# A change to a kernel

A Trainium2 kernel in Tile for eight cores. Each change is traced through the code before it is run; then its result is given, and at the end why.

## The inputs

From the reference program:

~~~python
kernel_name = 'mk_recurrent_d1_jaxref_r8_4da4af'
~~~

The reference program's inputs, by name, type and shape, before any split over the cores:

~~~text
L0_attn_x: bfloat16 [8, 512, 128]
L0_attn_Wkqv: bfloat16 [4, 128, 384]
L0_attn_Wm1: bfloat16 [4, 128, 256]
L0_attn_bm1: bfloat16 [4, 256]
L0_attn_Wm2: bfloat16 [4, 128, 128]
L0_attn_bm2: bfloat16 [4, 128]
L0_attn_gn_g: bfloat16 [4, 128]
L0_attn_gn_b: bfloat16 [4, 128]
L0_attn_Wf1: bfloat16 [4, 128, 256]
L0_attn_bf1: bfloat16 [4, 256]
L0_attn_Wf2: bfloat16 [4, 256, 128]
L0_attn_bf2: bfloat16 [4, 128]
L0_attn_ln_g: bfloat16 [4, 128]
L0_attn_ln_b: bfloat16 [4, 128]
L0_ffn_gate_w: bfloat16 [128, 8]
L0_ffn_w1: bfloat16 [8, 128, 512]
L0_ffn_b1: bfloat16 [8, 512]
L0_ffn_w2: bfloat16 [8, 512, 128]
L0_ffn_b2: bfloat16 [8, 128]
~~~

## The kernel

This version passes the check below.

~~~python
import numpy as np
import ml_dtypes
import concourse.bass as bass
import concourse.tile as tile
from concourse import mybir
from contextlib import ExitStack
BF = mybir.dt.bfloat16
FH = mybir.dt.float16
F32 = mybir.dt.float32
AF = mybir.ActivationFunctionType
OP = mybir.AluOpType
AX = mybir.AxisListType
L, S, D, NT, E = 4, 512, 128, 4, 8
ZS = 1.0 / 256.0
PS = 1.0 / 256.0
def input_shard_spec():
    return {"L0_attn_x": (("core_a", "core_b", "hbm"), None, None)}
def kernel(tc: tile.TileContext, ins: dict, outs: list) -> None:
    nc = tc.nc
    out = outs[0]
    V, A, P, T = nc.vector, nc.scalar, nc.gpsimd, nc.tensor
    eye = np.eye(128, dtype=np.float32)
    one = np.ones((128, 128), np.float32)
    tok = np.arange(512, dtype=np.float32).reshape(4, 128).T
    rn_np = (1.0 + np.sqrt(tok)) * np.sqrt(128.0) * ZS
    desc_np = np.tile(np.arange(8, 0, -1, dtype=np.float32)[None, :], (128, 4))
    cf_np = np.concatenate([rn_np, np.full((128, 4), -0.5), np.full((128, 4), 1e-5), desc_np], 1).astype(np.float32)
    blob = np.concatenate(
        [
            eye.astype(ml_dtypes.bfloat16).view(np.uint16),
            eye.astype(np.float16).view(np.uint16),
            (np.triu(one) * ZS).astype(np.float16).view(np.uint16),
            np.ascontiguousarray(cf_np).view(np.uint16),
        ],
        1,
    )
    c_d = nc.inline_tensor(np.ascontiguousarray(blob).view(np.float32), name="c_d")
    EPSM = float(1e-5 * PS * PS)
    with ExitStack() as es:
        cp = es.enter_context(tc.sbuf_pool(name="const", bufs=1))
        wk = es.enter_context(tc.sbuf_pool(name="work", bufs=2))
        sm = es.enter_context(tc.sbuf_pool(name="small", bufs=4))
        dr = es.enter_context(tc.tile_pool(name="dr", bufs=1, space=bass.MemoryType.DRAM))
        ps = es.enter_context(tc.psum_pool(name="ps", bufs=4))
        pz = es.enter_context(tc.psum_pool(name="pz", bufs=1))
        pm = es.enter_context(tc.psum_pool(name="pm", bufs=3))
        def pst(shape, dt=F32, name="c"):
            return ps.tile(shape, dt, tag="c", name=name)
        def pmt(shape, dt=F32, name="m"):
            return pm.tile(shape, dt, tag="m", name=name)
        misc = pz.tile([128, 256], F32, name="misc")
        X = cp.tile([128, 4, 128], BF, name="X")
        x_d = ins["L0_attn_x"][0]
        nc.sync.dma_start(out=X[:], in_=x_d.rearrange("(t p) d -> p t d", p=128))
        cst = cp.tile([128, blob.shape[1] // 2], F32, name="cst")
        nc.sync.dma_start(out=cst[:], in_=c_d[:])
        wkqv = [cp.tile([128, n, 384], BF, name=f"wkqv{n}") for n in (1, L - 1)]
        wm1 = [cp.tile([128, n, 256], BF, name=f"wm1{n}") for n in (1, L - 1)]
        wkqv_d = ins["L0_attn_Wkqv"].rearrange("l d f -> d l f")
        wm1_d = ins["L0_attn_Wm1"].rearrange("l d f -> d l f")
        nc.sync.dma_start(out=wkqv[0][:], in_=wkqv_d[:, 0:1, :])
        nc.sync.dma_start(out=wm1[0][:], in_=wm1_d[:, 0:1, :])
        R = cp.tile([128, 128], BF, name="R")
        rows, NR = {}, 40
        names = ["L0_attn_gn_g", "L0_attn_gn_b", "L0_attn_bf2", "L0_attn_ln_g", "L0_attn_ln_b", "L0_attn_bm2"]
        def param_rows(nms, eng):
            for nm in nms:
                r = 8 + 4 * names.index(nm)
                eng.dma_start(out=R[r : r + 4, :], in_=ins[nm][:, :])
                rows[nm] = r
        param_rows(names[3:], nc.sync)
        nc.sync.dma_start(out=R[32:40, :], in_=ins["L0_attn_bf1"].rearrange("l (h d) -> (l h) d", d=128))
        gw = cp.tile([128, 8], BF, name="gw")
        nc.sync.dma_start(out=gw[:], in_=ins["L0_ffn_gate_w"][:, :])
        XP = cp.tile([128, 4, 128], BF, name="XP")
        nc.sync.dma_start(out=XP[:], in_=x_d.rearrange("(p k) d -> p k d", k=4))
        wm2 = cp.tile([128, L, 128], BF, name="wm2")
        nc.sync.dma_start(out=wm2[:], in_=ins["L0_attn_Wm2"].rearrange("l d f -> d l f"))
        wf1 = cp.tile([128, L, 256], BF, name="wf1")
        nc.sync.dma_start(out=wf1[:], in_=ins["L0_attn_Wf1"].rearrange("l d f -> d l f"))
        wf2 = cp.tile([128, L, 2, 128], BF, name="wf2")
        nc.sync.dma_start(out=wf2[:], in_=ins["L0_attn_Wf2"].rearrange("l (h p) d -> p l h d", p=128))
        lgB = cp.tile([128, L, 128], BF, name="lgB")
        nc.sync.dma_start(out=lgB[:], in_=ins["L0_attn_ln_g"][:, :].partition_broadcast(128))
        lbB = cp.tile([128, L, 128], BF, name="lbB")
        nc.sync.dma_start(out=lbB[:], in_=ins["L0_attn_ln_b"][:, :].partition_broadcast(128))
        nc.sync.dma_start(out=wkqv[1][:], in_=wkqv_d[:, 1:L, :])
        nc.sync.dma_start(out=wm1[1][:], in_=wm1_d[:, 1:L, :])
        w1 = cp.tile([128, E, 128, 4], BF, name="w1")
        nc.sync.dma_start(out=w1[:].rearrange("p e f c -> p e (f c)"), in_=ins["L0_ffn_w1"].rearrange("e d f -> d e f"))
        w2 = cp.tile([128, E, 4, 128], BF, name="w2")
        nc.sync.dma_start(out=w2[:].rearrange("p e c d -> p e (c d)"), in_=ins["L0_ffn_w2"].rearrange("e (p c) d -> p e (c d)", p=128))
        b1r = cp.tile([8, 128, 4], BF, name="b1r")
        b2r = cp.tile([8, 128], BF, name="b2r")
        nc.sync.dma_start(out=b1r[:].rearrange("e f c -> e (f c)"), in_=ins["L0_ffn_b1"][:, :])
        nc.sync.dma_start(out=b2r[:], in_=ins["L0_ffn_b2"][:, :])
        identb = cst[:, 0:64].bitcast(BF)
        ident, upper = cst[:, 64:128].bitcast(FH), cst[:, 128:192].bitcast(FH)
        cf = cst[:, 192:236]
        rn, nhalf, epst = cf[:, 0:4], cf[:, 4:8], cf[:, 8:12]
        desc = cf[:, 12:44].rearrange("p (t e) -> p t e", e=8)
        onesb = cp.tile([128, 128], BF, name="onesb")
        invN = cp.tile([128, 128], BF, name="invN")
        inv128 = cp.tile([128, 128], BF, name="inv128")
        cent = cp.tile([128, 128], FH, name="cent")
        ones1_t = cp.tile([1, 256], FH, name="ones1")
        epsc_t = cp.tile([1, 1], FH, name="epsc")
        ones1, epsc = ones1_t[:], epsc_t[:]
        first = len(nc.cur_bb.bb.instructions)
        es.enter_context(nc.allow_low_precision(reason="rounded for the ones matmul either way"))
        wide = cp.tile([128, 256], BF, name="wide")
        V.memset(wide[:], 0.0)
        V.memset(epsc, float(np.sqrt(128 * 1e-5)))
        warm = cp.tile([1, 1], FH, name="warm")
        A.activation(out=warm[:], in_=epsc, func=AF.Gelu)
        V.memset(ones1, 1.0)
        V.memset(onesb[:], 1.0)
        V.memset(invN[:], 1.0 / 65536.0)
        V.memset(inv128[:], 1.0 / 128.0)
        P.dma_start(out=R[0:8, :], in_=ins["L0_attn_bm1"].rearrange("l (h d) -> (l h) d", d=128))
        param_rows(names[:3], P)
        def rsqrt(dst, src, n):
            P.tensor_tensor(out=dst, in0=src, in1=nhalf[:, 0:n], op=OP.pow)
        jobs, clock, banks = [], [0], [0, 0]
        class Job:
            def __init__(self, stages, deps=(), rel=None):
                self.stages, self.deps, self.rel = stages, list(deps), rel
                self.at, self.last, self.eng = 0, -1, None
                jobs.append(self)
            def step(self, budget):
                eng, cost, fn = self.stages[self.at][:3]
                need = self.stages[self.at][3:]
                if budget is None:
                    for d in need:
                        while d.at < len(d.stages):
                            d.step(None)
                else:
                    if any(d.at < len(d.stages) or d.last == clock[0] for d in need):
                        return False
                    if budget.get(eng, 0) < 0.5 * cost:
                        return False
                    if self.at and self.eng != eng and self.last == clock[0]:
                        return False
                    if not self.at:
                        if any(d.at < len(d.stages) or d.last == clock[0] for d in self.deps):
                            return False
                        if self.rel is not None and banks[0] >= 3:
                            return False
                    budget[eng] -= cost
                if not self.at and self.rel is not None:
                    banks[0] += 1
                fn()
                if self.at == self.rel:
                    if budget is None:
                        banks[0] -= 1
                    else:
                        banks[1] += 1
                self.last, self.eng = clock[0], eng
                self.at += 1
                return True
        def fill(keep=True, **budget):
            clock[0] += 1
            banks[:] = [banks[0] - banks[1], 0]
            for jb in list(jobs):
                while jb.at < len(jb.stages) and jb.step(budget):
                    pass
                if jb.at == len(jb.stages):
                    jobs.remove(jb)
            if keep:
                pulse(int(budget.get("T", 0) / 0.107))
        def force(jb):
            while jb.at < len(jb.stages):
                while not jb.at and jb.rel is not None and banks[0] - banks[1] >= 3:
                    o = next(o for o in jobs if o.rel is not None and 0 < o.at <= o.rel)
                    o.step(None)
                jb.step(None)
        def flush():
            while jobs:
                fill(T=9, V=9, A=9, P=9, keep=False)
        def pulse(n):
            for _ in range(n):
                T.matmul(misc[:, 0:256], lhsT=wide[:, 0:128], rhs=wide[:], start=True, stop=True)
        PT = cp.tile([128, 40], F32, name="PT")
        bmA = cp.tile([128, L], F32, name="bmA")
        bmG = cp.tile([128, L], F32, name="bmG")
        bmS = cp.tile([128, L], F32, name="bmS")
        ngn = cp.tile([128, L], F32, name="ngn")
        gbm = cp.tile([128, L], F32, name="gbm")
        def params():
            pt_ps = pmt([128, 64], BF, "pt_ps")
            T.transpose(pt_ps[:, 0:NR], R[0:NR, :], identb[0:NR, 0:NR])
            V.tensor_copy(out=PT[:, 0:NR], in_=pt_ps[:, 0:NR])
        def params2():
            V.tensor_scalar(out=bmG[:], in0=PT[:, 1:8:2], scalar1=0.5, scalar2=None, op0=OP.mult)
            V.tensor_scalar(out=bmA[:], in0=PT[:, 0:8:2], scalar1=PS, scalar2=None, op0=OP.mult)
        def params3():
            g = PT[:, rows["L0_attn_gn_g"] : rows["L0_attn_gn_g"] + 4]
            V.tensor_scalar(out=bmS[:], in0=PT[:, rows["L0_attn_bm2"] : rows["L0_attn_bm2"] + 4], scalar1=PS, scalar2=None, op0=OP.mult)
            V.tensor_scalar(out=ngn[:], in0=g, scalar1=-1.0, scalar2=None, op0=OP.mult)
            V.tensor_tensor(out=gbm[:], in0=g, in1=bmS[:], op=OP.mult)
        def par(nm, i):
            return PT[:, rows[nm] + i : rows[nm] + i + 1]
        AT, W1f, W2h, Wbar, Wf2c, bfr, gbb, b2c = ([None] * L for _ in range(8))
        tmp = {}
        def prep_a(l):
            def t(i):
                def f():
                    if i == 0:
                        tmp["tpw", l] = pmt([128, 3, 128], BF, "tpw")
                    T.transpose(tmp["tpw", l][:, i, :], wkqv[l > 0][:, max(l - 1, 0), i * 128 : (i + 1) * 128], identb)
                return f
            def ev():
                tmp["wT", l] = wk.tile([128, 3, 128], BF, name="wT")
                A.activation(out=tmp["wT", l][:], in_=tmp["tpw", l][:], func=AF.Copy)
            def f1():
                tmp["fold", l] = pmt([128, 384], F32, "fold")
                wT = tmp["wT", l]
                T.matmul(tmp["fold", l][:, 0:128], lhsT=wT[:, 1, :], rhs=wT[:, 0, :], start=True, stop=True)
            def f2():
                T.matmul(tmp["fold", l][:, 128:384], lhsT=tmp["wT", l][:, 2, :], rhs=wm1[l > 0][:, max(l - 1, 0), :], start=True, stop=True)
            def ev2():
                fw = cp.tile([128, 384], FH, name=f"fw{l}")
                A.activation(out=fw[:], in_=tmp["fold", l][:], func=AF.Copy)
                AT[l], W1f[l] = fw[:, 0:128], fw[:, 128:384]
            return [("T", 0.1, t(0)), ("T", 0.1, t(1)), ("T", 0.1, t(2)), ("A", 0.37, ev), ("T", 0.1, f1), ("T", 0.2, f2), ("A", 0.37, ev2)]
        def prep_b1(l):
            def h2_():
                h2 = W2h[l] = cp.tile([128, 128], BF, name=f"w2h{l}")
                ws = tmp["ws", l] = cp.tile([128, 1], F32, name=f"ws{l}")
                A.activation(out=h2[:], in_=wm2[:, l, :], func=AF.Copy, scale=0.5, accum_out=ws[:])
            def wb_():
                wb = Wbar[l] = cp.tile([128, 128], BF, name=f"wb{l}")
                A.activation(out=wb[:], in_=invN[:], func=AF.Copy, scale=tmp["ws", l][:])
            return [("A", 0.25, h2_), ("A", 0.25, wb_)]
        def prep_c(l):
            def cc_():
                cc = b2c[l] = cp.tile([128, 2], BF, name=f"b2c{l}")
                V.tensor_copy(out=cc[:, 0:1], in_=par("L0_attn_bf2", l))
                V.tensor_scalar(out=cc[:, 1:2], in0=par("L0_attn_bm2", l), scalar1=PS, scalar2=None, op0=OP.mult)
                g = gbb[l] = cp.tile([128, 1], F32, name=f"gbb{l}")
                V.tensor_tensor(out=g[:], in0=par("L0_attn_gn_b", l), in1=par("L0_attn_bf2", l), op=OP.add)
            def bp_():
                tmp["bp", l] = pmt([128, 2], F32, "bp")
                for h in range(2):
                    T.matmul(tmp["bp", l][:, h : h + 1], lhsT=wf1[:, l, h * 128 : h * 128 + 128], rhs=b2c[l][:, 0:1], start=True, stop=True)
            def br_():
                br = bfr[l] = cp.tile([128, 2], F32, name=f"bfr{l}")
                V.tensor_tensor(out=br[:], in0=PT[:, 32 + 2 * l : 34 + 2 * l], in1=tmp["bp", l][:], op=OP.subtract)
            return [("V", 0.2, cc_), ("T", 0.1, bp_), ("V", 0.07, br_)]
        def prep_b2(l):
            def rs_(h):
                def f():
                    if h == 0:
                        tmp["rs", l] = cp.tile([128, 2], F32, name=f"rs{l}")
                    junk = wk.tile([128, 128], BF, name="junk")
                    A.activation(out=junk[:], in_=wf2[:, l, h, :], func=AF.Copy, scale=-1.0 / 128, accum_out=tmp["rs", l][:, h : h + 1])
                return f
            def wc_(h):
                def f():
                    if h == 0:
                        Wf2c[l] = cp.tile([128, 2, 128], FH, name=f"wf2c{l}")
                    A.activation(out=Wf2c[l][:, h, :], in_=wf2[:, l, h, :], func=AF.Identity, bias=tmp["rs", l][:, h : h + 1])
                return f
            return [("A", 0.25, rs_(0)), ("A", 0.25, rs_(1)), ("A", 0.25, wc_(0)), ("A", 0.25, wc_(1))]
        def now(stages):
            for _, _, f in stages:
                f()
        def stats(x, name, ts):
            m = cp.tile([128, len(ts), 2], F32, name=f"mv{name}")
            sts = [sm.tile([128, 6], F32, name="st0") for _ in ts]
            for k, t in enumerate(ts):
                V.bn_stats(out=sts[k][:], in_=x[:, t, :])
            for k, t in enumerate(ts):
                V.bn_aggr(out=m[:, k, :], in_=sts[k][:])
            v = sm.tile([128, 4], F32, name="ve0")[:, 0 : len(ts)]
            V.tensor_tensor(out=v, in0=m[:, :, 1], in1=epst[:, 0 : len(ts)], op=OP.add)
            r = cp.tile([128, len(ts)], F32, name=f"rstd{name}")
            rsqrt(r[:], v, len(ts))
            return m, r
        def new_h(eng):
            h = wk.tile([128, 4, 132], FH, name="htok")
            eng.memset(h[:, :, 128:129], 1.0)
            return h
        pulse(14)
        pa0 = prep_a(0)
        now(pa0[:4])
        pulse(3)
        now(pa0[4:])
        htok = new_h(V)
        xnT = cp.tile([128, 512], FH, name="xnT")
        mr = [stats(X, f"a{hf}", (2 * hf, 2 * hf + 1)) for hf in range(2)]
        V.tensor_scalar(out=cent[:], in0=ident, scalar1=-1.0 / 128.0, scalar2=None, op0=OP.add)
        for hf in range(2):
            mv0, rstd0 = mr[hf]
            tp = pst([128, 2, 128], FH, "tp")
            for k in range(2):
                t = 2 * hf + k
                V.tensor_scalar(out=htok[:, t, 0:128], in0=X[:, t, :], scalar1=mv0[:, k, 0:1], scalar2=rstd0[:, k : k + 1], op0=OP.subtract, op1=OP.mult)
                T.transpose(tp[:, k, :], htok[:, t, 0:128], ident)
            A.activation(out=xnT[:, hf * 256 : hf * 256 + 256], in_=tp[:].rearrange("p t d -> p (t d)"), func=AF.Copy)
        mvp, rstdp = stats(XP, "p", (0, 1, 2, 3))
        xT = cp.tile([128, 512], BF, name="xT")
        xnP = cp.tile([128, 512], FH, name="xnP")
        lg = cp.tile([128, 4, 8], F32, name="lg")
        dd = cp.tile([128, 4, 8], F32, name="dd")
        m8 = cp.tile([128, 4, 8], F32, name="m8")
        sel = cp.tile([128, 4, 8], F32, name="sel")
        selb = cp.tile([128, 8, 4], BF, name="selb")
        sT32 = cp.tile([32, 128], BF, name="sT32")
        sd = dr.tile([8, 512], BF, name="sd")
        selB = cp.tile([128, 8, 512], BF, name="selB")
        sel8 = cp.tile([8, 512], BF, name="sel8")
        te = cp.tile([128, 4, 8], F32, name="te")
        dn = cp.tile([128, 4, 8], F32, name="dn")
        cw = cp.tile([128, 4], F32, name="cw")
        hcw = cp.tile([128, 4], F32, name="hcw")
        xm = cp.tile([128, 8, 512], FH, name="xm")
        hm = cp.tile([128, 4, 512], FH, name="hm")
        yacc = cp.tile([128, 4, 128], F32, name="yacc")
        ff = cp.tile([128, 4, 128], F32, name="ff")
        gg = cp.tile([128, 4, 128], F32, name="gg")
        xo = cp.tile([128, 4, 128], F32, name="xo")
        B4 = [128, 4, 8]
        def route_t():
            xp = tmp["xp"] = pmt([128, 4, 128], BF, "xp")
            for t in range(4):
                T.transpose(xp[:, t, :], XP[:, t, :], identb)
        def route_x():
            A.activation(out=xT[:], in_=tmp["xp"][:].rearrange("p t d -> p (t d)"), func=AF.Copy)
        def route_l():
            lp = tmp["lp"] = pmt([128, 5, 8], F32, "lp")
            for t in range(4):
                T.matmul(lp[:, t, :], lhsT=xT[:, t * 128 : (t + 1) * 128], rhs=gw[:], start=True, stop=True)
            T.matmul(lp[:, 4, :], lhsT=onesb[:], rhs=gw[:], start=True, stop=True)
        def route_g():
            lp = tmp["lp"]
            gsum = sm.tile([128, 8], F32, name="gsum")
            V.tensor_copy(out=gsum[:], in_=lp[:, 4, :])
            nm = sm.tile([128, 4], F32, name="nm")
            V.tensor_scalar(out=nm[:], in0=mvp[:, :, 0], scalar1=-1.0, scalar2=None, op0=OP.mult)
            for t in range(4):
                V.scalar_tensor_tensor(out=lg[:, t, :], in0=gsum[:], scalar=nm[:, t : t + 1], in1=lp[:, t, :], op0=OP.mult, op1=OP.add)
        def route_m():
            lm = sm.tile([128, 4], F32, name="lm")
            V.tensor_reduce(out=lm[:], in_=lg[:], axis=AX.X, op=OP.max)
            V.tensor_tensor(out=dd[:], in0=lg[:], in1=lm[:].unsqueeze(2).to_broadcast(B4), op=OP.subtract)
            V.scalar_tensor_tensor(out=m8[:], in0=dd[:], scalar=0.0, in1=desc, op0=OP.is_ge, op1=OP.mult)
            fm = sm.tile([128, 4], F32, name="fm")
            V.tensor_reduce(out=fm[:], in_=m8[:], axis=AX.X, op=OP.max)
            V.tensor_tensor(out=selb[:].rearrange("p e t -> p t e"), in0=m8[:], in1=fm[:].unsqueeze(2).to_broadcast(B4), op=OP.is_equal)
            V.tensor_tensor(out=sel[:], in0=m8[:], in1=fm[:].unsqueeze(2).to_broadcast(B4), op=OP.is_equal)
        def route_s():
            tmp["sp_"] = pmt([32, 128], BF, "sp_")
            T.transpose(tmp["sp_"][:], selb[:].rearrange("p e t -> p (e t)"), identb)
        def route_d():
            V.tensor_copy(out=sT32[:], in_=tmp["sp_"][:])
            nc.sync.dma_start(out=sd[:, :].rearrange("e (t p) -> (e t) p", p=128), in_=sT32[:])
            nc.sync.dma_start(out=selB[:], in_=sd[:, :].partition_broadcast(128))
            nc.sync.dma_start(out=sel8[:], in_=sd[:, :])
            V.tensor_tensor(out=dd[:], in0=dd[:], in1=rstdp[:].unsqueeze(2).to_broadcast(B4), op=OP.mult)
        def route_e():
            A.activation(out=te[:], in_=dd[:], func=AF.Tanh, scale=0.5)
        def route_w():
            V.tensor_scalar(out=dn[:], in0=te[:], scalar1=-1.0, scalar2=1.0, op0=OP.mult, op1=OP.add)
            V.reciprocal(out=dn[:], in_=dn[:])
            V.scalar_tensor_tensor(out=dn[:], in0=te[:], scalar=1.0, in1=dn[:], op0=OP.add, op1=OP.mult)
            V.tensor_reduce(out=cw[:], in_=dn[:], axis=AX.X, op=OP.add)
            V.reciprocal(out=cw[:], in_=cw[:])
            V.tensor_scalar(out=hcw[:], in0=cw[:], scalar1=0.5, scalar2=None, op0=OP.mult)
        def route_p():
            P.tensor_copy(out=xnP[:].rearrange("d (k p) -> d k p", k=4), in_=xnT[:].rearrange("d (p k) -> d k p", k=4))
        def moe_xm(e):
            eng, key, cost = (V, "V", 0.34) if e < 5 else (P, "P", 1.1)
            return [(key, cost, lambda: eng.tensor_tensor(out=xm[:, e, :], in0=xnP[:], in1=selB[:, e, :], op=OP.mult))]
        EO = [5, 0, 6, 1, 2, 7, 3, 4]
        def moe_w1(c, hf, jx):
            sl = slice(hf * 256, hf * 256 + 256)
            k = ("hp", c, hf)
            def mm(e):
                def f():
                    if e < 0:
                        tmp[k] = pmt([128, 256], F32, "hp")
                        T.matmul(tmp[k][:], lhsT=b1r[:, :, c], rhs=sel8[:, sl], start=True, stop=False)
                    else:
                        T.matmul(tmp[k][:], lhsT=w1[:, e, :, c], rhs=xm[:, e, sl], start=False, stop=(e == EO[-1]))
                return f
            ev = lambda: A.activation(out=hm[:, c, sl], in_=tmp[k][:], func=AF.Gelu)
            return [("T", 0.12, mm(-1))] + [("T", 0.12, mm(e), jx[e]) for e in EO] + [("A", 0.27, ev)]
        def moe_w2(e, hf):
            ts = slice(2 * hf, 2 * hf + 2)
            key = ("yp", e, hf)
            def mm(k, c):
                def f():
                    t = 2 * hf + k
                    if (k, c) == (0, 0):
                        tmp[key] = pmt([128, 2, 128], F32, "yp")
                    T.matmul(tmp[key][:, k, :], lhsT=hm[:, c, t * 128 : (t + 1) * 128], rhs=w2[:, e, c, :], start=(c == 0), stop=(c == 3))
                return f
            def ev():
                if e == 0:
                    V.tensor_copy(out=yacc[:, ts, :], in_=tmp[key][:])
                else:
                    V.copy_predicated(yacc[:, ts, :], sel[:, ts, e].unsqueeze(2).to_broadcast([128, 2, 128]).bitcast(mybir.dt.uint32), tmp[key][:])
            return [("T", 0.06, mm(k, c)) for k in range(2) for c in range(4)] + [("V", 0.34, ev)]
        def moe_end(hf):
            ts = slice(2 * hf, 2 * hf + 2)
            key = ("e", hf)
            def b():
                tmp[key] = pmt([128, 2, 128], F32, "bp2")
                for k in range(2):
                    t = 2 * hf + k
                    T.matmul(tmp[key][:, k, :], lhsT=sel8[:, t * 128 : (t + 1) * 128], rhs=b2r[:], start=True, stop=True)
            def f():
                V.tensor_tensor(out=ff[:, ts, :], in0=yacc[:, ts, :], in1=tmp[key][:], op=OP.add)
            def th(k):
                def g():
                    t = 2 * hf + k
                    if k == 0:
                        tmp["tg", hf] = cp.tile([128, 2, 128], F32, name=f"tg{hf}")
                    A.activation(out=tmp["tg", hf][:, k, :], in_=ff[:, t, :], func=AF.Tanh, scale=hcw[:, t : t + 1])
                return g
            def g1():
                V.tensor_tensor(out=ff[:, ts, :], in0=ff[:, ts, :], in1=hcw[:, ts].unsqueeze(2).to_broadcast([128, 2, 128]), op=OP.mult)
            def g2():
                V.scalar_tensor_tensor(out=gg[:, ts, :], in0=tmp["tg", hf][:], scalar=1.0, in1=ff[:, ts, :], op0=OP.add, op1=OP.mult)
            return [("T", 0.1, b), ("V", 0.34, f), ("A", 0.3, th(0)), ("A", 0.3, th(1)), ("V", 0.34, g1), ("V", 0.34, g2)]
        def queue_jobs():
            Job([("V", 0.8, route_w)])
            def prep(l):
                preps[l] = [Job(prep_a(l), rel=6), Job(prep_b1(l)), Job(prep_c(l), rel=2), Job(prep_b2(l))]
            prep(1)
        def queue_moe():
            jx = [Job(moe_xm(e)) for e in range(E)]
            preps[2] = [Job(prep_a(2), rel=6), Job(prep_b1(2)), Job(prep_c(2), rel=2), Job(prep_b2(2))]
            j1 = [[Job(moe_w1(c, hf, jx), rel=9) for c in range(4)] for hf in range(2)]
            preps[3] = [Job(prep_a(3), rel=6), Job(prep_b1(3)), Job(prep_c(3), rel=2), Job(prep_b2(3))]
            for hf in range(2):
                j2 = [Job(moe_w2(e, hf), deps=j1[hf], rel=8) for e in range(E)]
                Job(moe_end(hf), deps=j2, rel=1)
        fin, preps = {}, {}
        def evac(eng, dst, src):
            if eng is A:
                A.activation(out=dst, in_=src, func=AF.Copy)
            else:
                V.tensor_copy(out=dst, in_=src)
        def layer(l, hT, htok):
            last = l == L - 1
            for jb in preps.get(l, ()):
                force(jb)
            HS = [slice(0, 256), slice(256, 512)]
            TS = [slice(t * 128, t * 128 + 128) for t in range(4)]
            qT = wk.tile([128, 512], FH, name="qT")
            for hf in range(2):
                qp = pst([128, 256], F32, "qp")
                T.matmul(qp[:], lhsT=AT[l], rhs=hT[:, HS[hf]], start=True, stop=True)
                evac(A if hf == 0 else V, qT[:, HS[hf]], qp[:])
                if l == 0:
                    pulse(2)
            Hp = pst([128, 3, 129], F32, "Hp")
            Hs = wk.tile([128, 3, 132], FH, name="Hs")
            sT = wk.tile([128, 4, 128], FH, name="sT")
            zs = wk.tile([128, 4, 128], FH, name="zs")
            rT = wk.tile([128, 512], FH, name="rT")
            hb = wk.tile([128, 512], FH, name="hb")
            def gram(c, t):
                T.matmul(Hp[:, c, :], lhsT=htok[:, t, 0:128], rhs=htok[:, t, 0:129], start=(t == 0), stop=(t == c))
            sps = []
            def score(hf):
                sp = pst([128, 260], F32, "sp")
                sps.append(sp)
                for k in range(2):
                    t = 2 * hf + k
                    T.matmul(sp[:, k * 128 : k * 128 + 128], lhsT=hT[:, TS[t]], rhs=qT[:, TS[t]], start=True, stop=True)
                V.tensor_tensor(out=sT[:, 2 * hf : 2 * hf + 2, :], in0=sp[:, 0:256].rearrange("p (k i) -> p k i", k=2), in1=upper.unsqueeze(1).to_broadcast([128, 2, 128]), op=OP.mult)
            for c, t in ((0, 0), (1, 0), (1, 1), (2, 0), (2, 1)):
                gram(c, t)
            score(0)
            gram(2, 2)
            A.activation(out=Hs[:, :, 0:129], in_=Hp[:], func=AF.Copy, scale=ZS)
            score(1)
            if l == 0:
                route_t()
                params()
                route_x()
            else:
                fill(T=0.5, V=0.34, A=0.3)
            if l:
                for hf in range(2):
                    P.tensor_scalar(out=hb[:, HS[hf]], in0=hT[:, HS[hf]], scalar1=gbb[l][:], scalar2=None, op0=OP.add)
            if l == 0:
                route_p()
            tq = sps[1][:, 256:260]
            zps = [None, None]
            def zmm(o, t, c0, c1):
                if t:
                    T.matmul(o, lhsT=qT[:, TS[t]], rhs=Hs[:, t - 1, c0:c1], start=True, stop=False)
                T.matmul(o, lhsT=sT[:, t, :], rhs=htok[:, t, c0:c1], start=(t == 0), stop=True)
            def zmain(hf):
                zps[hf] = pst([128, 256], F32, "zp")
                for k in range(2):
                    zmm(zps[hf][:, k * 128 : k * 128 + 128], 2 * hf + k, 0, 128)
            def zevac(hf):
                evac(A, zs[:, 2 * hf : 2 * hf + 2, :], zps[hf][:, 0:256].rearrange("p (k e) -> p k e", k=2))
            zmain(0)
            zevac(0)
            for t in range(4):
                zmm(tq[:, t : t + 1], t, 128, 129)
            c1_ = sm.tile([128, 4], F32, name="c1")
            V.tensor_tensor(out=c1_[:], in0=tq, in1=rn, op=OP.max)
            cc = sm.tile([128, 4], F32, name="cc")
            V.scalar_tensor_tensor(out=cc[:], in0=tq, scalar=-1.0, in1=c1_[:], op0=OP.mult, op1=OP.max)
            rc = sm.tile([128, 4], F32, name="rc")
            V.reciprocal(out=rc[:], in_=cc[:])
            zmain(1)
            zevac(1)
            dgs = [wk.tile([128, 128], FH, name="dg", bufs=4) for _ in range(4)]
            for t in range(4):
                V.tensor_scalar(out=dgs[t][:], in0=ident, scalar1=rc[:, t : t + 1], scalar2=None, op0=OP.mult)
            if l == 0:
                params2()
            fill(T=0.6 if l else 0.8, A=0.55)
            for hf in range(2):
                rp = pst([128, 2, 128], F32, "rp")
                for k in range(2):
                    t = 2 * hf + k
                    T.matmul(rp[:, k, :], lhsT=zs[:, t, :], rhs=dgs[t][:], start=True, stop=True)
                evac(A if hf == 0 else V, rT[:, HS[hf]], rp[:].rearrange("p k i -> p (k i)"))
            if l == 0:
                now(prep_b1(0))
                params3()
                pc0 = prep_c(0)
                now(pc0[:1])
                for hf in range(2):
                    P.tensor_scalar(out=hb[:, HS[hf]], in0=hT[:, HS[hf]], scalar1=gbb[l][:], scalar2=None, op0=OP.add)
                route_l()
                route_g()
                fill(T=0.5)
            else:
                fill(T=0.5, V=0.68, P=3.0, A=0.27)
            pp = wk.tile([128, 512], FH, name="pp")
            pab = sm.tile([128, 2], BF, name="pab")
            eab = sm.tile([128, 2], BF, name="eab")
            gps, aps, mps = [], [], []
            for hf in range(2):
                for lst, h in ((gps, 1), (aps, 0)):
                    o = pst([128, 256], F32, "ga")
                    T.matmul(o[:], lhsT=W1f[l][:, h * 128 : h * 128 + 128], rhs=rT[:, HS[hf]], start=True, stop=True)
                    lst.append(o)
                th = wk.tile([128, 256], FH, name="th")
                A.activation(out=th[:], in_=gps[hf][:], func=AF.Tanh, bias=bmG[:, l : l + 1], scale=0.5)
                ab = wk.tile([128, 256], FH, name="ab")
                A.activation(out=ab[:], in_=aps[hf][:], func=AF.Identity, bias=bmA[:, l : l + 1], scale=PS)
                w = wk.tile([128, 256], FH, name="w")
                V.scalar_tensor_tensor(out=w[:], in0=gps[hf][:], scalar=PT[:, 2 * l + 1 : 2 * l + 2], in1=ab[:], op0=OP.add, op1=OP.mult)
                V.scalar_tensor_tensor(out=pp[:, HS[hf]], in0=th[:], scalar=1.0, in1=w[:], op0=OP.add, op1=OP.mult, accum_out=pab[:, hf : hf + 1])
            if l == 0:
                now(prep_b2(0)[:2])
                queue_jobs()
            fill(T=1.2, A=0.5)
            mm = None
            for hf in range(2):
                mp = pst([128, 256], F32, "mp")
                mps.append(mp)
            fps = [pst([128, 260], F32, "fp")]
            mm = fps[0][:, 256:258]
            for hf in range(2):
                mp = mps[hf]
                T.matmul(mp[:], lhsT=W2h[l][:], rhs=pp[:, HS[hf]], start=True, stop=True)
                if hf == 0:
                    fill(T=0.3, **({"V": 0.34} if l else {}))
                sq = wk.tile([128, 256], BF, name="sq")
                A.activation(out=sq[:], in_=mp[:], func=AF.Square, bias=bmS[:, l : l + 1], accum_out=eab[:, hf : hf + 1])
            T.matmul(mm[:, 0:1], lhsT=inv128[:], rhs=b2c[l][:, 1:2], start=True, stop=False)
            for k in range(2):
                T.matmul(mm[:, 0:1], lhsT=Wbar[l][:], rhs=pab[:, k : k + 1], start=False, stop=(k == 1))
            if l == 0:
                route_m()
            ms = sm.tile([128, 2], F32, name="ms")
            V.tensor_copy(out=ms[:, 0:1], in_=mm[:, 0:1])
            V.tensor_scalar(out=ms[:, 1:2], in0=ms[:, 0:1], scalar1=ms[:, 0:1], scalar2=EPSM, op0=OP.mult, op1=OP.subtract)
            mg = sm.tile([128, 1], F32, name="mg")
            V.tensor_scalar(out=mg[:], in0=ms[:, 0:1], scalar1=ngn[:, l : l + 1], scalar2=gbm[:, l : l + 1], op0=OP.mult, op1=OP.add)
            if l == 0:
                fill(T=0.6)
                route_s()
            else:
                fill(T=0.6)
            for hf in range(2):
                T.matmul(mm[:, 1:2], lhsT=invN[:], rhs=eab[:, hf : hf + 1], start=(hf == 0), stop=(hf == 1))
            vv = sm.tile([128, 1], F32, name="vv")
            V.tensor_scalar(out=vv[:], in0=mm[:, 1:2], scalar1=ms[:, 1:2], scalar2=None, op0=OP.subtract)
            rr = sm.tile([128, 1], F32, name="rr")
            rsqrt(rr[:], vv[:], 1)
            if l == 0:
                now(prep_b2(0)[2:])
            us = []
            for hf in range(2):
                u = wk.tile([128, 256], F32, name="u")
                A.activation(out=u[:], in_=mps[hf][:], func=AF.Identity, bias=mg[:], scale=par("L0_attn_gn_g", l))
                us.append(u)
            if l == 0:
                now(pc0[1:])
                route_d()
            if l == 0:
                route_e()
                fill(T=0.8)
            else:
                fill(T=0.9, V=0.68, A=0.55)
            y = wk.tile([128, 512], FH, name="y")
            gl = [wk.tile([128, 512], FH, name=f"gl{h}") for h in range(2)]
            for hf in range(2):
                V.scalar_tensor_tensor(out=y[:, HS[hf]], in0=us[hf][:], scalar=rr[:], in1=hb[:, HS[hf]], op0=OP.mult, op1=OP.add)
                for h in range(2):
                    fp = (fps.pop() if fps else pst([128, 256], F32, "fp"))[:, 0:256]
                    T.matmul(fp, lhsT=wf1[:, l, h * 128 : (h + 1) * 128], rhs=y[:, HS[hf]], start=True, stop=True)
                    A.activation(out=gl[h][:, HS[hf]], in_=fp, func=AF.Gelu, bias=bfr[l][:, h : h + 1])
            dps = []
            for hf in range(2):
                dp = pst([128, 2, 129], F32, "dp")
                for k in range(2):
                    T.matmul(dp[:, k, 128:129], lhsT=ones1[:, 0:128], rhs=epsc, start=True, stop=True)
                dps.append(dp)
            fill(T=0.7, V=1.4, A=0.65, P=0.6)
            nh = new_h(P) if not last else None
            hTn = wk.tile([128, 512], FH, name="hT") if not last else None
            rss = []
            for hf in range(2):
                dp = dps[hf]
                for k in range(2):
                    t = 2 * hf + k
                    sl = slice(t, 512, 4) if last else TS[t]
                    T.matmul(dp[:, k, 0:128], lhsT=y[:, sl], rhs=cent[:], start=True, stop=False)
                    T.matmul(dp[:, k, 0:128], lhsT=gl[0][:, sl], rhs=Wf2c[l][:, 0, :], start=False, stop=False)
                    T.matmul(dp[:, k, 0:128], lhsT=gl[1][:, sl], rhs=Wf2c[l][:, 1, :], start=False, stop=True)
                ve = sm.tile([128, 2], F32, name="ve")
                for k in range(2):
                    sq = wk.tile([128, 129], BF, name="sq2")
                    A.activation(out=sq[:], in_=dp[:, k, :], func=AF.Square, scale=float(1.0 / np.sqrt(128.0)), accum_out=ve[:, k : k + 1])
                rs = sm.tile([128, 2], F32, name="rsd")
                rsqrt(rs[:], ve[:], 2)
                rss.append(rs)
            if last:
                fill(keep=False, T=1.5, V=1.0, A=0.6)
                lb2 = lbB[:, l, :].unsqueeze(1).to_broadcast([128, 2, 128])
                for hf in range(2):
                    hs2 = slice(2 * hf, 2 * hf + 2)
                    for k in range(2):
                        t = 2 * hf + k
                        V.scalar_tensor_tensor(out=xo[:, t, :], in0=dps[hf][:, k, 0:128], scalar=rss[hf][:, k : k + 1], in1=lgB[:, l, :], op0=OP.mult, op1=OP.mult)
                    P.tensor_tensor(out=xo[:, hs2, :], in0=xo[:, hs2, :], in1=lb2, op=OP.add)
                    fill(keep=False, T=1.5, V=1.0, A=0.6)
                flush()
                for hf in range(2):
                    hs2 = slice(2 * hf, 2 * hf + 2)
                    V.tensor_tensor(out=xo[:, hs2, :], in0=xo[:, hs2, :], in1=gg[:, hs2, :], op=OP.mult)
                    V.tensor_tensor(out=fin["mine"][hf][:], in0=xo[:, hs2, :], in1=XP[:, hs2, :], op=OP.add)
                return None, None
            fill(T=1.2, V=0.68, A=0.9)
            lgp, lbp = par("L0_attn_ln_g", l), par("L0_attn_ln_b", l)
            for hf in range(2):
                hs2 = slice(2 * hf, 2 * hf + 2)
                xg = wk.tile([128, 2, 128], FH, name="xg")
                V.tensor_tensor(out=xg[:], in0=dps[hf][:, :, 0:128], in1=rss[hf][:].unsqueeze(2).to_broadcast([128, 2, 128]), op=OP.mult)
                tp = pst([128, 2, 128], FH, "tp")
                for k in range(2):
                    T.transpose(tp[:, k, :], xg[:, k, :], ident)
                tf = tp[:].rearrange("p t d -> p (t d)")
                xq = wk.tile([128, 2, 128], FH, name="xq")
                V.tensor_tensor(out=xq[:], in0=xg[:], in1=lgB[:, l, :].unsqueeze(1).to_broadcast([128, 2, 128]), op=OP.mult)
                if hf == 0:
                    A.activation(out=hTn[:, HS[hf]], in_=tf, func=AF.Identity, bias=lbp, scale=lgp)
                else:
                    V.tensor_scalar(out=hTn[:, HS[hf]], in0=tf, scalar1=lgp, scalar2=lbp, op0=OP.mult, op1=OP.add)
                P.tensor_tensor(out=nh[:, hs2, 0:128], in0=xq[:], in1=lbB[:, l, :].unsqueeze(1).to_broadcast([128, 2, 128]), op=OP.add)
            if l == 0:
                queue_moe()
                fill(T=0.5, P=3.3, A=0.4)
            else:
                fill(T=0.3, A=0.55)
            return hTn, nh
        fin["mine"] = [cp.tile([128, 2, 128], BF, name=f"mine{i}") for i in range(2)]
        hT = xnT
        for l in range(L):
            hT, htok = layer(l, hT, htok)
        prev = {}
        for i in list(nc.cur_bb.bb.instructions)[first:]:
            if i.engine not in [e.engine for e in (V, A, P, T)]:
                continue
            if i.engine in prev:
                tc.add_manual_dep(i, prev[i.engine], mybir.DependencyInfo(mybir.DependencyClass.NoSync, mybir.DependencyReason.DATA), reason="order")
            prev[i.engine] = i.name
        mine = fin["mine"]
        every = [cp.tile([128, 8, 256], BF, name=f"every{i}") for i in range(2)]
        with tc.collective(replica_groups=[list(range(8))], shared_outs=[every[0][:], every[1][:]], sems=2) as cc:
            for i in range(2):
                cc.remote_dma_broadcast_einops(every[i][:], mine[i][:].rearrange("p t d -> p (t d)"), remote_sem=cc.sems[i], repeat="R p f -> S p R f")
            for i in range(2):
                cc.wait_inc(cc.sems[i], 16, acquire=[every[i][:]])
        for i in range(2):
            nc.sync.dma_start(
                out=out[:, :, :].rearrange("r (p k) d -> p r k d", k=4)[:, :, 2 * i : 2 * i + 2, :],
                in_=every[i][:].rearrange("p r (k d) -> p r k d", d=128),
            )
~~~

## The check

Each version is built for the chip and then run in the instruction-level simulator with its race detector on. The run must end, and the outputs must be finite and agree with the reference within bounds. A version can fail by a data race, a semaphore race, a deadlock, NaN or inf, wrong values, a read of memory that it has not written, or a refusal by the build. The simulator fills memory that was never written with NaN and refuses most reads of bytes that still belong to an earlier tile. Tile gives a tile its slot at its first write; tiles of one tag take their slots in the order in which the code first writes them, while other ready work may be reordered; a deadlock over slots is found when the kernel is built. The race detector takes semaphore waits and drains, with what follows from them, as order. Queue order serves between TensorE's matmuls and transposes, except in the row-tile case below; on another engine it does not order a compute instruction's write after an earlier compute instruction's read, whatever the distance. It also counts as data races, when nothing orders them, two engines on one PSUM bank and 32-partition quadrant, reads included; two matmuls from different row tiles of one tiling mode into one bank and quadrant; and two Pool instructions in which different Q7 cores both read or both write the same 16 partitions, the cores being counted from each operand's start partition. A wait on an engine's compute instruction covers its earlier compute instructions. Most reads of SBUF or PSUM bytes last written under another tensor's name are refused, padding included.

## Change 1, to the kernel above

~~~diff
--- before.py
+++ after.py
@@ -121,6 +121,7 @@
         param_rows(names[:3], P)
         def rsqrt(dst, src, n):
             P.tensor_tensor(out=dst, in0=src, in1=nhalf[:, 0:n], op=OP.pow)
+        NB = [2]
         jobs, clock, banks = [], [0], [0, 0]
         class Job:
             def __init__(self, stages, deps=(), rel=None):
@@ -144,7 +145,7 @@
                     if not self.at:
                         if any(d.at < len(d.stages) or d.last == clock[0] for d in self.deps):
                             return False
-                        if self.rel is not None and banks[0] >= 3:
+                        if self.rel is not None and banks[0] >= NB[0]:
                             return False
                     budget[eng] -= cost
                 if not self.at and self.rel is not None:
@@ -170,7 +171,7 @@
                 pulse(int(budget.get("T", 0) / 0.107))
         def force(jb):
             while jb.at < len(jb.stages):
-                while not jb.at and jb.rel is not None and banks[0] - banks[1] >= 3:
+                while not jb.at and jb.rel is not None and banks[0] - banks[1] >= NB[0]:
                     o = next(o for o in jobs if o.rel is not None and 0 < o.at <= o.rel)
                     o.step(None)
                 jb.step(None)
@@ -373,19 +374,18 @@
             eng, key, cost = (V, "V", 0.34) if e < 5 else (P, "P", 1.1)
             return [(key, cost, lambda: eng.tensor_tensor(out=xm[:, e, :], in0=xnP[:], in1=selB[:, e, :], op=OP.mult))]
         EO = [5, 0, 6, 1, 2, 7, 3, 4]
-        def moe_w1(c, hf, jx):
-            sl = slice(hf * 256, hf * 256 + 256)
-            k = ("hp", c, hf)
+        def moe_w1(c, jx):
+            k = ("hp", c)
             def mm(e):
                 def f():
                     if e < 0:
-                        tmp[k] = pmt([128, 256], F32, "hp")
-                        T.matmul(tmp[k][:], lhsT=b1r[:, :, c], rhs=sel8[:, sl], start=True, stop=False)
+                        tmp[k] = pmt([128, 512], F32, "hp")
+                        T.matmul(tmp[k][:], lhsT=b1r[:, :, c], rhs=sel8[:], start=True, stop=False)
                     else:
-                        T.matmul(tmp[k][:], lhsT=w1[:, e, :, c], rhs=xm[:, e, sl], start=False, stop=(e == EO[-1]))
+                        T.matmul(tmp[k][:], lhsT=w1[:, e, :, c], rhs=xm[:, e, :], start=False, stop=(e == EO[-1]))
                 return f
-            ev = lambda: A.activation(out=hm[:, c, sl], in_=tmp[k][:], func=AF.Gelu)
-            return [("T", 0.12, mm(-1))] + [("T", 0.12, mm(e), jx[e]) for e in EO] + [("A", 0.27, ev)]
+            ev = lambda: A.activation(out=hm[:, c, :], in_=tmp[k][:], func=AF.Gelu)
+            return [("T", 0.23, mm(-1))] + [("T", 0.23, mm(e), jx[e]) for e in EO] + [("A", 0.48, ev)]
         def moe_w2(e, hf):
             ts = slice(2 * hf, 2 * hf + 2)
             key = ("yp", e, hf)
@@ -429,13 +429,14 @@
             def prep(l):
                 preps[l] = [Job(prep_a(l), rel=6), Job(prep_b1(l)), Job(prep_c(l), rel=2), Job(prep_b2(l))]
             prep(1)
+            prep(2)
+            prep(3)
         def queue_moe():
+            NB[0] = 3
             jx = [Job(moe_xm(e)) for e in range(E)]
-            preps[2] = [Job(prep_a(2), rel=6), Job(prep_b1(2)), Job(prep_c(2), rel=2), Job(prep_b2(2))]
-            j1 = [[Job(moe_w1(c, hf, jx), rel=9) for c in range(4)] for hf in range(2)]
-            preps[3] = [Job(prep_a(3), rel=6), Job(prep_b1(3)), Job(prep_c(3), rel=2), Job(prep_b2(3))]
-            for hf in range(2):
-                j2 = [Job(moe_w2(e, hf), deps=j1[hf], rel=8) for e in range(E)]
+            j1 = [Job(moe_w1(c, jx), rel=9) for c in range(4)]
+            for hf in range(2):
+                j2 = [Job(moe_w2(e, hf), deps=j1, rel=8) for e in range(E)]
                 Job(moe_end(hf), deps=j2, rel=1)
         fin, preps = {}, {}
         def evac(eng, dst, src):
~~~

### Trace

1. The hunks in order.
 - `NB = [2]` is a Python cap on open jobs, and no chip memory is touched.
 - `step` and `force` compare `banks` with `NB[0]` instead of 3. This governs tiles of tag "m" in pool `pm` (`bufs=3`).
 - `moe_w1(c, jx)` uses one [128, 512] F32 tile per c instead of two of 256. It reads all of `sel8` and `xm[:, e, :]`, and writes `hm[:, c, :]`. Its costs become 0.23 and 0.48.
 - `queue_jobs` now also calls `prep(2)` and `prep(3)`.
 - `queue_moe` sets `NB[0] = 3`, drops the prep jobs, builds 4 w1 jobs, and makes both halves' w2 jobs depend on all four.

2. Shape of the new hp tile. 512 F32 are 2048 bytes, exactly one PSUM bank, and the moving size is 512, the limit the Trainium skill's PSUM page gives for one matmul. `pz` takes 1 bank, `ps` 4 and `pm` 3, which makes 8, unchanged. `lhsT=b1r[:, :, c]` is [8, 128] and `sel8[:]` is [8, 512]; both start at partition 0. This closes.

3. Values in the widened w1. The nine matmuls form one group: start on the bias matmul, stop on `EO[-1]` = 4. Each waits in Python for `jx[e]`. The Gelu writes all 512 columns of `hm[:, c, :]`. The w2 jobs read `hm[:, c, t*128:...]` for all c and carry `deps=j1`, so every column is written earlier in program order. This closes.

4. Earlier preps. `prep_a(2)` reads `wkqv[1][:, 1, ...]` and `wm1[1]`, whole tiles loaded by DMA at the top. `prep_c(2)` reads `PT`, written by `params()`, which precedes `queue_jobs`. No read comes before its write, and `fw{l}`, `w2h{l}` and the rest keep their names. This closes.

5. How many tiles of tag "m" are open in layer 0? The cap counts only Job tiles. The direct calls (`route_s`, `now(pc0[1:])`) go through `pmt` without touching `banks`. The first fills after `queue_jobs` in layer 0, in code order: `fill(T=1.2, A=0.5)`; `fill(T=0.3)` inside the mps loop; `fill(T=0.6)` then `route_s()`; `fill(T=0.8)` after `route_e`; then `fill(T=0.7, V=1.4, A=0.65, P=0.6)`.

6. First fill by hand, T=1.2, A=0.5, banks [0, 0].
 - route_w: V is 0, refused.
 - prep_a(1): three T stages, T falls to 0.9, banks[0]=1, tpw1 is written. Its fourth stage is on A, and `self.eng != eng and self.last == clock[0]` refuses it.
 - prep_b1(1): two A stages of 0.25, A falls to 0.
 - prep_c(1): V is 0, refused. prep_b2(1): A is 0, refused.
 - prep_a(2): `banks[0] >= NB[0]` is 1 >= 2, false, so it starts. T falls to 0.6, banks[0]=2, tpw2 is written. Its A stage is refused in the same way.
 - prep_a(3): 2 >= 2, refused.
 Two tiles, tpw1 and tpw2, are now written and unread.

7. The next two fills. `fill(T=0.3)` and `fill(T=0.6)` give no A and no V. The next stage of prep_a(1) and of prep_a(2) is `("A", 0.37, ev)`; 0 < 0.185 refuses both. prep_a(3) is refused by the cap. So both tiles are still open at `route_s()`.

8. `route_s()` takes `pmt([32, 128], BF, "sp_")` and transposes into it. `lp`, `xp` and `pt_ps` have had their reads already. Three tiles are open: tpw1, tpw2, sp_. All three slots are held.

9. Next comes `now(pc0[1:])`, without a fill in between: `bp_` takes `pmt([128, 2], F32, "bp")` and writes it with two matmuls, and `br_` reads it on V. Only after that does `route_d()` run `V.tensor_copy(out=sT32[:], in_=tmp["sp_"][:])`. So bp is a fourth tile of the tag, first written while tpw1, tpw2 and sp_ all still have readers ahead in the code.

10. Could a reader move up and free a slot? The closing loop over `nc.cur_bb.bb.instructions[first:]` adds a manual dependency from each V, A, P or T instruction to its predecessor on that engine, so the code order holds per engine.
 - sp_: its reader, the sT32 copy, stands on V after `br_`, which needs the bp matmuls. This path is a cycle.
 - tpw1 and tpw2: the evictions `ev` are on A and come at the earliest in the fill with A=0.65. That stands after `route_e`'s Tanh, which reads `dd` after the multiply in `route_d` (V, after `br_`), and after the FFN Gelus, whose matmuls stand on T after bp. This path is a cycle as well.
 No slot can be freed before the bp matmul.

11. Check against the earlier kernel, where this sequence must fit. There only prep(1) was queued; prep_a(1) held tpw1, and prep_c(1) could not start without V budget. tpw1, sp_ and bp are three tiles in three slots, an exact fit. The added prep_a(2) is the fourth. A cap of 2 leaves one slot for direct use, while the overlap of sp_ and bp needs two.

12. Remaining places, briefly. With `NB[0] = 3` from `queue_moe` on, no direct `pmt` call follows, since every other one sits under `l == 0` earlier. `force` finds an open job to drain when the cap is met. No new semaphores or cross-engine accesses are added by hand.

13. Weighing. The widened w1 and the moved preps look sound in values and banks. The slot cycle at bp in layer 0 follows from fixed Python budgets and enforced engine order, so it holds on every schedule and is met when the kernel is built. The forecast is a deadlock over the slots of tag "m".

Verdict before the run: it deadlocks (chance of passing: 3 in 100).

### Result

The version deadlocked.

~~~text
concourse.bass_interp.DeadlockException: Deadlock detected!
Tile bp_504 (needed by I-505, InstMatmult from kernel.py::246) is waiting for a slot of tag 'm' of pool 'pm' (bufs=3); all of that tag's slots are held by sp__489, tpw_439, tpw_448.
If the tiles on a line above must be live at the same time, raise bufs= for their tag or give some of them another tag.
Core 0, ins I-506, InstMatmult from kernel.py::246 deadlocked waiting for instruction I-505, InstMatmult from kernel.py::246 to start in instruction I-506
Core 0, ins I-508, InstTensorTensor from kernel.py::249 deadlocked waiting for instruction I-505, InstMatmult from kernel.py::246 to complete in instruction I-508
Core 0, ins I-508, InstTensorTensor from kernel.py::249 deadlocked waiting for instruction I-506, InstMatmult from kernel.py::246 to complete in instruction I-508
Core 0, ins I-509, InstTensorCopy from kernel.py::357 deadlocked waiting for instruction I-508, InstTensorTensor from kernel.py::249 to start in instruction I-509
Core 0, ins I-510, InstDMACopy from kernel.py::358 deadlocked waiting for instruction I-509, InstTensorCopy from kernel.py::357 to complete in instruction I-510
Core 0, ins I-511, InstDMACopy from kernel.py::359 deadlocked waiting for instruction I-510, InstDMACopy from kernel.py::358 to complete in instruction I-511
Core 0, ins I-512, InstDMACopy from kernel.py::360 deadlocked waiting for instruction I-510, InstDMACopy from kernel.py::358 to complete in instruction I-512
Core 0, ins I-513, InstTensorTensor from kernel.py::361 deadlocked waiting for instruction I-509, InstTensorCopy from kernel.py::357 to start in instruction I-513
Core 0, ins I-514, InstActivation from kernel.py::363 deadlocked waiting for instruction I-513, InstTensorTensor from kernel.py::361 to complete in instruction I-514
Core 0, ins I-515, InstMatmult from kernel.py::183 deadlocked waiting for instruction I-506, InstMat
~~~

## Trying a fix

Steps 6 to 9 found this: tpw_439 and tpw_448 are the tiles of prep_a(1) and prep_a(2), sp__489 is route_s's, and bp_504, needed by I-505, is the fourth of three. `NB = [2]` leaves one slot for two direct tiles; this repair leaves two.

~~~diff
--- before.py
+++ after.py
@@ -122,5 +122,5 @@
         def rsqrt(dst, src, n):
             P.tensor_tensor(out=dst, in0=src, in1=nhalf[:, 0:n], op=OP.pow)
-        NB = [2]
+        NB = [1]
         jobs, clock, banks = [], [0], [0, 0]
         class Job:
~~~

With a cap of 1, prep_a(2) cannot open before `queue_moe` sets 3, so tpw, sp_ and bp fill exactly three slots. Afterwards only jobs take the tag. prep_a(1) reaches ev2 before layer 1, so only prep_a(2) and prep_a(3) can share the two wT slots. The main risk left is the untested order of the widened w1 jobs and forced preps, which the deadlock hid; it looks small. Chance of passing: 90 in 100.

The patched version passed the check.

The run confirms that a cap of 1 removes the slot cycle, with the widened w1 jobs and the moved `prep(2)` and `prep(3)` calls kept; it was not run on a chip. The patch cures the fault. It gives up overlap: `prep_a(2)` no longer opens before `queue_moe`, and `prep_c(1)`, which the kernel before the change starts in the fill with V=1.4, is refused there by the cap, as it already was with a cap of 2. Reading `sp_` before `bp` is written would be another place to mend.

## Why change 1 failed

Tile's rule decides the case: a slot comes free only once every access to its tile is done, and the manual "order" dependencies in the code keep each engine from reordering its way out. Before the change only layer 1's preps were queued, so one job tile was open beside the two direct ones, although the cap itself was 3.

On a chip. The build stops while the instructions are being ordered, so no program exists and nothing reaches a chip.

The trace in hindsight. Steps 6 to 10 decided it, and their counts hold. Three details are false, and none changes the outcome. In step 6 the A stage of `prep_a(2)` is not refused in the same way as that of `prep_a(1)`: A is already 0 by then, and the budget test, which comes before the engine test in `step`, refuses it. In step 3 only the eight expert matmuls wait for `jx[e]`; the bias matmul has no such wait. In step 12 not every other direct call sits under `l == 0`: `now(pa0[:4])` and `now(pa0[4:])` take their tiles before the layer loop. It holds all the same that none follows `queue_moe`. Step 11's exact fit of three before the change holds too. The doubts closed in steps 2 to 4 and 12, on the 512-column `hp` tile, its values and the earlier preps, are borne out: the patched version keeps these lines and passes, though under its lower cap `prep_a(2)` opens later than step 6 counted. No step rested on left-out lines.

To carry over. When a change lets more queued jobs hold slots of a tag that direct calls also use, count at each direct allocation every tile of that tag whose last access is still to come, with the engine budgets of the fills in between. A cap that counts only the jobs is enough by itself only if it leaves room for the largest number of direct tiles live at once; otherwise the queue and the budgets must keep the open jobs below it, as they did before the change.
